# A change to a kernel

A Trainium2 kernel in raw Bass. Each change is traced through the code before it is run; then its result is given, and at the end why.

## The inputs

The reference program's inputs, by name, type and shape:

~~~text
x: float32 [3125, 128]
src: int32 [100000]
dst: int32 [100000]
edge_attr_64: float32 [100000, 64]
edge_type_16: int32 [100000]
L0_gnn_We1: float32 [320, 32]
L0_gnn_be1: float32 [32]
L0_gnn_We2: float32 [32, 128]
L0_gnn_be2: float32 [128]
L0_gnn_Wn1: float32 [256, 64]
L0_gnn_bn1: float32 [64]
L0_gnn_Wn2: float32 [64, 128]
L0_gnn_bn2: float32 [128]
L1_gnn_W: float32 [128, 128]
L1_gnn_a_src: float32 [4, 32]
L1_gnn_a_tgt: float32 [4, 32]
L2_gnn_W: float32 [128, 128]
L2_gnn_a_left: float32 [16, 8]
L2_gnn_a_right: float32 [16, 8]
L2_gnn_bias: float32 [128]
L3_gnn_bases: float32 [8, 128, 128]
L3_gnn_coefficients: float32 [16, 8]
L3_gnn_w_self: float32 [128, 128]
~~~

## The kernel

This version passes the check below. Parts that the changes do not touch are left out, as marked.

~~~python
import math
from contextlib import ExitStack
from itertools import chain
import concourse.bass as bass
from concourse import mybir
ALU = mybir.AluOpType
ACT = mybir.ActivationFunctionType
AX = mybir.AxisListType
F32 = mybir.dt.float32
I32 = mybir.dt.int32
BF16 = mybir.dt.bfloat16
SP, DVE, ACTE = mybir.EngineType.SP, mybir.EngineType.DVE, mybir.EngineType.Activation
F16 = mybir.dt.float16
P = 128
N_NODES = 3125
N_BINS = -(-N_NODES // P)
N_ROWS = N_BINS * P
FULL = N_NODES // P
LAST = N_NODES - FULL * P
D = 128
N_EDGES = 100000
SORT_P = 125
SORT_J = N_EDGES // SORT_P
TILES = 4
BLOCK = TILES * P
HALF_TILES = TILES // 2
HALF = HALF_TILES * P
N_HALVES = (N_EDGES + N_BINS * (HALF - 1)) // HALF
UNROLL = 16
GROUP = 8
WIDE = 2 * GROUP
N_BLOCKS = -(-N_HALVES // (2 * UNROLL)) * UNROLL
N_HALVES = 2 * N_BLOCKS
N_POS = N_BLOCKS * BLOCK
EDGE_D = 64
N_REL, N_BASES = 16, 8
HID1, HID2 = 32, 64
IN_D = EDGE_D + HID1
EPS = 1e-5
BIG = 1e30
DW = 4
# ... lines 42 to 46 left out
CHUNK = 5
# ... lines 48 to 56 left out
    for _ in extra:
# ... lines 58 to 76 left out
class Chain:
    def __init__(self, eng, sem):
        self.eng, self.sem, self.n = eng, sem, 0
    def do(self, ins):
        self.n += 1
        ins.then_inc(self.sem, 1)
        self.eng.wait_ge(self.sem, self.n)
class Core:
# ... lines 85 to 95 left out
    def ps(self, name, shape=(P, 512)):
        return self.ctx.enter_context(self.nc.psum_tensor(f"{self.tag}_ps_{name}", list(shape), F32))
# ... lines 98 to 104 left out
def constants(nc, g):
    with Core(nc, "con") as c:
# ... lines 107 to 109 left out
        def _(gp):
            ch = Chain(gp, s_c)
            ch.do(gp.memset(g.ident[:], 0.0))
            ch.do(gp.affine_select(out=g.ident[:], in_=g.ident[:], compare_op=ALU.not_equal, fill=1.0,
                                   base=0, pattern=[[-1, P]], channel_multiplier=1))
            ch.do(gp.memset(g.ones[:], 1.0))
            ch.do(gp.affine_select(out=g.earlier[:], in_=g.ones[:], compare_op=ALU.is_gt, fill=0.0,
                                   base=0, pattern=[[1, P]], channel_multiplier=-1))
# ... lines 118 to 149 left out
def bin_counts(v, sort, s_count, n):
    for a in range(N_BINS):
        if a >= len(sort.in_bin):
            v.wait_ge(s_count, n + a + 1 - len(sort.in_bin))
        v.tensor_scalar(sort.in_bin[a % len(sort.in_bin)], sort.bin_f[:], float(a), 0.0, ALU.is_equal, ALU.add,
                        accum_out=sort.counts[:, a:a + 1]).then_inc(s_count, 1)
        yield
def block_tables(v, ch, g, sort, turn, bins_i, bins_f, starts):
    s_row, s_col, s_past, s_tab = turn
    total = sort.p_total[:, 0:N_BINS]
    yield ch.do(v.tensor_single_scalar(sort.upto[:], total, float(HALF - 1), ALU.add))
    yield ch.do(v.tensor_copy(sort.blocks_i[:], sort.upto[:]))
    yield ch.do(v.tensor_single_scalar(sort.blocks_i[:], sort.blocks_i[:], HALF.bit_length() - 1,
                                       ALU.logical_shift_right))
    yield ch.do(v.tensor_copy(sort.blocks[:], sort.blocks_i[:]))
# ... lines 165 to 175 stand in the diff
    v.tensor_copy(sort.cols[:, 0:1], sort.p_total[0:N_BINS, P:P + 1])
    ch.do(v.tensor_copy(sort.cols[:, 1:2], sort.p_total[0:N_BINS, 2 * P:2 * P + 1]))
    blocks = g.iota_blocks[0:N_BINS, 0:N_HALVES]
    yield v.tensor_scalar(sort.past[:, 0, :], blocks, sort.cols[:, 0:1], None, ALU.is_ge)
    yield ch.do(v.tensor_scalar(sort.past[:, 1, :], blocks, sort.cols[:, 0:1], sort.cols[:, 1:2], ALU.is_ge, ALU.mult))
    v.sem_inc(s_past, 1)
    yield
    yield
    v.wait_ge(s_tab, 1)
    yield ch.do(v.tensor_single_scalar(bins_f[:], sort.p_pos[:, 0:N_HALVES], float(N_BINS - 1), ALU.min))
    yield v.tensor_copy(bins_i[:], bins_f[0:1, :])
    yield v.scalar_tensor_tensor(starts[:], g.iota_blocks[:, 0:N_HALVES], float(HALF), sort.p_tab[:, 0:N_HALVES],
                                 ALU.mult, ALU.add)
    yield ch.do(v.tensor_scalar(sort.none[:], sort.p_pos[:, 0:N_HALVES], float(N_BINS), float(N_POS),
                                ALU.is_ge, ALU.mult))
    yield ch.do(v.tensor_tensor(starts[:], starts[:], sort.none[:], ALU.add))
def table_turns(pe, g, sort, turn):
    s_row, s_col, s_past, s_tab = turn
    pe.wait_ge(s_row, 1)
    pe.transpose(sort.p_total[0:N_BINS, P:2 * P], sort.upto[:], g.ident[:])
    pe.transpose(sort.p_total[0:N_BINS, 2 * P:3 * P], sort.step[:], g.ident[:]).then_inc(s_col, 1)
def table_sums(pe, g, sort, turn):
    s_row, s_col, s_past, s_tab = turn
# ... lines 199 to 202 left out
def source_words(v, g, s_ord, s_res, s_src):
    def done(n):
        v.wait_ge(s_ord, n)
    v.tensor_tensor(g.X[:], g.X[:], g.H[:], ALU.add).then_inc(s_res, 1)
# ... lines 207 to 212 left out
    for bit in range(1, LEVELS):
        ins = v.tensor_single_scalar(p_i[:, bit:bit + 1], p_i[:, 0:1], bit, ALU.logical_shift_right)
    ins.then_inc(s_ord, 1)
# ... lines 216 to 223 left out
    v.tensor_scalar(g.sign[:, 0:LEVELS], g.sign[:, 0:LEVELS], -2.0, 1.0, ALU.mult, ALU.add).then_inc(s_ord, 1)
    done(6)
    v.tensor_single_scalar(g.less_sign[:], g.sign[:], -1.0, ALU.mult)
    v.tensor_tensor(g.turn_sign[:], g.sign[:, 0:LEVELS], g.sign[:, 1:LEVELS + 1], ALU.mult).then_inc(s_ord, 1)
    for _ in range(SRC_AT - 4):
# ... lines 229 to 236 left out
    v.scalar_tensor_tensor(dst_i, dst_i, float(N_REL), mixed_f, ALU.mult, ALU.add).then_inc(s_ord, 1)
# ... lines 238 to 240 left out
    v.tensor_single_scalar(real, src_i, float(P), ALU.add).then_inc(s_ord, 1)
# ... lines 242 to 255 left out
    counted.bin_f, counted.counts = mixed.bitcast(BF16)[:, 0:SORT_J], g.counts
# ... lines 257 to 267 left out
def relation_weights(v, g, s_in, s_wall):
    v.wait_ge(s_in, 32)
    per_base = g.coef[:].rearrange("p (r b) -> p r b", b=N_BASES)
    wide, n = [D, 4, D], 0
    for r in range(0, N_REL, 4):
        wall = g.wall[:, r:r + 4, :]
        for b in range(N_BASES):
            ge(v, s_wall, n)
            v.tensor_tensor(g.part[:] if b else wall, g.bases[:, b, :].unsqueeze(1).broadcast_to(wide),
                            per_base[:, r:r + 4, b:b + 1].broadcast_to(wide), ALU.mult).then_inc(s_wall, 1)
            n += 1
            yield
            if b:
                v.wait_ge(s_wall, n)
                v.tensor_tensor(wall, wall, g.part[:], ALU.add).then_inc(s_wall, 1)
                n += 1
                yield
def sort_rows(v, ch, here, there, width):
    size = 2
    while size <= width:
# ... lines 288 to 292 left out
        here, there = there, here
        step = half // 2
        while step:
# ... lines 296 to 298 left out
            here, there = there, here
# ... lines 300 to 313 left out
def ordered_rows(v, g, s_ord, n):
    here, there = g.words_in[:].bitcast(F32), g.words[:].bitcast(F32)
    size = 2
    while size <= WORDS:
        step = size // 2
        while step:
# ... lines 320 to 322 left out
            here, there, step = there, here, step // 2
# ... lines 324 to 329 left out
def merged_rows(v, g, s_mrg, s_swap):
    here, there = g.words[:].bitcast(F32), g.words_in[:].bitcast(F32)
# ... lines 332 to 334 left out
    for level in range(1, LEVELS + 1):
        for bit in range(level - 1, -1, -1):
# ... lines 337 to 344 left out
            v.tensor_scalar(turned, other, far, None, ALU.mult).then_inc(s_mrg, 1)
            n += 1
            v.wait_ge(s_mrg, n)
            v.scalar_tensor_tensor(there, here, own, turned, ALU.mult, ALU.min).then_inc(s_mrg, 1)
            n += 1
            here, there = there, here
        yield
        v.wait_ge(s_mrg, n)
        v.tensor_scalar(there, here, g.sign[:, 0:1], None, ALU.mult).then_inc(s_mrg, 1)
        n += 1
        here, there = there, here
        step = WORDS // 2
        while step:
# ... lines 358 to 361 left out
            here, there, step = there, here, step // 2
def swap_rows(sp, g, s_mrg, s_out, s_swap):
    here, there = g.words, g.words_in
    other = g.H[:].rearrange("p a f -> p (a f)")[:, 0:WORDS]
    n = 0
    for level in range(1, LEVELS + 1):
        for bit in range(level - 1, -1, -1):
            ge(sp, s_mrg, n)
            for mine, far in partners(2 ** bit):
                sp.dma_start(other[mine, :], here[far, :].bitcast(F32)).then_inc(s_swap, 16)
            n += 2
            here, there = there, here
        n += 1 + WORDS.bit_length() - 1
        if WORDS.bit_length() % 2:
            here, there = there, here
    sp.wait_ge(s_mrg, n)
    sp.dma_start(g.words_dram.rearrange("(p f) -> p f", p=P), here[:]).then_inc(s_out, 16)
    sp.wait_ge(s_out, 16)
# ... lines 380 to 386 stand in the diff
        ch.do(v.tensor_single_scalar(sort.in_bin[0], sort.bin_f[:], float(a), ALU.is_equal))
        ch.do(v.tensor_tensor_scan(sort.rank[:], sort.in_bin[0], sort.in_bin[0], 0.0, ALU.add, ALU.max))
        ins = v.scalar_tensor_tensor(sort.pick[:, a % PICKS, :], sort.rank[:], sort.base[0:SORT_P, a:a + 1],
                                     sort.in_bin[0], ALU.add, ALU.mult)
        ch.do(ins)
        v.sem_inc(s_pick, 1)
    v.wait_ge(s_pos, N_BINS)
    for n, half in enumerate(HALVES):
        ch.do(v.tensor_copy(pos_i[:, half], sort.p_place[n][0:SORT_P, 0:SORT_J // 2]))
def sum_bins(pe, g, sort, s_pick, s_pos):
    for a in range(N_BINS):
        pe.wait_ge(s_pick, a + 1)
        for n, half in enumerate(HALVES):
            mm = pe.matmul(sort.p_place[n][0:SORT_P, 0:SORT_J // 2], g.ident[0:SORT_P, 0:SORT_P],
                           sort.pick[:, a % PICKS, half], start=(a == 0), stop=(a == N_BINS - 1))
        mm.then_inc(s_pos, 1)
def as_blocks(rec_dram):
    return rec_dram.rearrange("(k p t) w -> p k (t w)", p=P, t=HALF_TILES)
def opening(nc, g, args, edges_dram, rec_d_dram):
    with Core(nc, "ord") as c:
        sort = Shared()
# ... lines 408 to 410 left out
        sort.bin_i = c.sb("bin_i", [SORT_P, SORT_J], I32)
        sort.bin_f, hot = c.sb("bin_f", [SORT_P, SORT_J], BF16), c.sb("hot", [SORT_P, SORT_J])
        sort.in_bin = [c.sb(f"in_bin{n}", [SORT_P, SORT_J], BF16)[:] for n in range(4)]
        sort.rank = c.sb("rank", [SORT_P, SORT_J], F16)
        pos_i = c.sb("pos_i", [SORT_P, SORT_J], I32)
        spare = c.sb("spare", [SORT_K, 12 * BLOCK + 1], I32)[:]
        mixed, tidy = (spare[:, n * BLOCK * DW:(n + 1) * BLOCK * DW].rearrange("p (e w) -> p e w", w=DW) for n in range(2))
        slots_a, slots_b, slot_no, aims = (spare[:, (8 + n) * BLOCK:(9 + n) * BLOCK] for n in range(4))
        row_base = spare[:, 12 * BLOCK:12 * BLOCK + 1].bitcast(F32)
        sort.pick = c.sb("pick", [SORT_P, PICKS, SORT_J])
        sort.counts = c.sb("counts", [SORT_P, N_BINS + 1])
        sort.blocks_i = c.sb("blocks_i", [P, N_BINS], I32)
        sort.blocks, sort.upto, sort.base, sort.step = (
            c.sb(n, [P, N_BINS]) for n in ("blocks", "upto", "base", "step"))
        sort.past, sort.none = c.sb("past", [N_BINS, 2, N_HALVES]), c.sb("none", [P, N_HALVES])
        sort.cols = c.sb("cols", [N_BINS, 2])
        bins_f = c.sb("bins_f", [P, N_HALVES])
        down = c.sb("down", [SORT_P, 1])
        recs = c.sb("recs", [SORT_P, SORT_J, DW], I32)
# ... lines 430 to 438 stand in the diff
                c.sem(n) for n in
                "dst src next z v cnt mm flag recs out emp em done sc id vu w0 upick upos node back aims tidy put "
                "slot mean std rstd h t tc m mc row count".split())
        turn, s_x = c.sems("turn", 4), c.sems("x", N_BINS // CHUNK)
        block = c.block()
        by_edge = "(p j) -> p j"
        chunks = [range(a, min(a + CHUNK, N_BINS)) for a in range(0, N_BINS, CHUNK)]
        groups = [range(a, min(a + 4, N_BINS)) for a in range(0, N_BINS, 4)]
        @block.sync
        def _(sp):
            first, loads = first_weights(g, args), weight_loads(g, args)
            sp.dma_start(dst_i[:], args["dst"].rearrange(by_edge, p=SORT_P)).then_inc(s_dst, 16)
            for bins in chunks:
                last = min(bins[-1] + 1, FULL)
                sp.dma_start(g.X[:, bins[0]:last, :], args["x"][bins[0] * P:last * P, :].rearrange(
                    "(a b) f -> b a f", b=P)).then_inc(s_x[bins[0] // CHUNK], 16)
            sp.wait_ge(s_z, 3)
            sp.dma_start(g.X[0:LAST, FULL, :], args["x"][FULL * P:N_NODES, :]).then_inc(s_x[-1], 16)
            sp.dma_start(next_i[0:SORT_P - 1, :],
                         args["dst"].rearrange(by_edge, p=SORT_P)[1:SORT_P, 0:1],
                         allow_slow_non_contiguous=True).then_inc(s_next, 16)
# ... lines 460 to 468 stand in the diff
                         recs[:].rearrange("p j w -> p (j w)")).then_inc(s_out, 16)
# ... lines 470 to 483 stand in the diff
                    sp.dma_start(mixed, rec_d_dram[blocks, :].rearrange("(k e) w -> k e w", e=BLOCK)
                                 ).then_inc(s_back, 16)
                    sp.wait_ge(s_back, 16 * (3 * n + 1))
                    sp.wait_ge(s_aims, n + 1)
                    sp.dma_start(g.rec_b_dram[blocks, :].rearrange("(k e) w -> k e w", e=BLOCK), tidy
                                 ).then_inc(s_back, 16)
                    sp.dma_start(g.dst_d_dram[blocks].rearrange("(k e) -> k e", e=BLOCK), aims).then_inc(s_back, 16)
                    sp.wait_ge(s_back, 16 * (3 * n + 3))
        @block.scalar
        def _(act):
            act.wait_ge(s_dst, 16)
            act.copy(dst_f, dst_i[:]).then_inc(s_recs, 1)
            for n, bins in enumerate(chunks):
                act.wait_ge(s_x[n], 16 if n + 1 < len(chunks) else 32)
                for a in bins:
                    ins = act.activation(g.H[:, a, :], g.X[:, a, :], ACT.Copy, accum_out=g.mu[:, a:a + 1])
                ins.then_inc(s_mean, 1)
                act.wait_ge(s_mean, 2 * n + 1)
                here = slice(bins[0], bins[-1] + 1)
                act.mul(g.mu[:, here], g.mu[:, here], -1.0 / D).then_inc(s_mean, 1)
                act.wait_ge(s_mean, 2 * n + 2)
                for a in bins:
# ... lines 506 to 537 stand in the diff
            for n, _ in enumerate(bin_counts(v, sort, s_count, 0)):
                if n == N_BINS - 6:
                    v.wait_ge(s_next, 16)
                    ch.do(v.tensor_copy(next_f[:], next_i[:]))
                    v.wait_ge(s_recs, 1)
# ... lines 543 to 558 stand in the diff
            v.tensor_scalar(g.node[:], bins_f[:], float(P), g.iota_p[:], ALU.mult, ALU.add)
# ... lines 560 to 570 stand in the diff
                v.wait_ge(s_slot, 2)
                for n in range(2):
                    v.wait_ge(s_back, 16 * (3 * n + 1))
                    s_u.do(v.tensor_single_scalar(slots_a, mixed[:, :, 1].bitcast(F32), float(4 * BLOCK * N_BINS), ALU.add))
                    s_u.do(v.tensor_single_scalar(slots_a, slots_a, 12, ALU.logical_shift_left))
                    s_u.do(v.tensor_tensor(slots_a, slots_a, slot_no, ALU.bitwise_or))
                    by_node = sort_rows(v, s_u, slots_a.bitcast(F32), slots_b.bitcast(F32), HALF).bitcast(I32)
                    s_u.do(v.tensor_single_scalar(slots_a, by_node, BLOCK - 1, ALU.bitwise_and))
                    s_u.do(v.tensor_scalar(slots_a, slots_a, row_base, float(n * SORT_K * BLOCK), ALU.add, ALU.add))
                    v.sem_inc(s_tidy, 1)
                    v.wait_ge(s_put, 16 * BLOCK * (n + 1))
                    v.tensor_copy(aims, tidy[:, :, 1].bitcast(F32)).then_inc(s_aims, 1)
                    v.wait_ge(s_back, 16 * (3 * n + 3))
        @block.tensor
        def _(pe):
            def turn_nodes(n):
                pe.wait_ge(s_h, n + 1)
                if n >= 2:
                    pe.wait_ge(s_tc, n - 1)
                bins = groups[n]
# ... lines 591 to 619 stand in the diff
            gp.iota(recs[:, :, 2], pattern=[[1, SORT_J]], base=0, channel_multiplier=SORT_J).then_inc(s_id, 1)
            gp.iota(recs[:, :, 3].bitcast(F32), pattern=[[1, SORT_J]], base=0, channel_multiplier=SORT_J,
                    allow_small_or_imprecise_dtypes=True).then_inc(s_id, 1)
            gp.memset(g.rec_d[:], 0).then_inc(s_emp, 1)
            gp.wait_ge(s_emp, 1)
            gp.memset(g.rec_d[:, :, 1:2].bitcast(F32), float(-2 * N_ROWS)).then_inc(s_emp, 1)
            gp.iota(g.words[:], pattern=[[1 << INDEX_BIT, WORDS]], base=0,
                    channel_multiplier=(WORDS // 4) << INDEX_BIT)
            gp.memset(g.acc[:], 0.0)
            gp.wait_ge(s_flag, 1)
            unsorted = gp.value_load(g.unsorted[0:1, 0:1], min_val=0, max_val=1)
            with gp.If(unsorted > 0):
                gp.wait_ge(s_done, 1)
                gp.wait_ge(s_em, 16)
                for j in range(SORT_J):
                    gp.indirect_dma_start(rec_d_dram, bass.IndirectOffsetOnAxis(pos_i[:, j:j + 1], axis=0),
                                          recs[:, j, :], None).then_inc(s_sc, 16)
                gp.iota(slot_no, pattern=[[1, BLOCK]], base=0, channel_multiplier=0).then_inc(s_slot, 1)
# ... lines 638 to 644 left out
def layer_norm(v, ch, g, s_var, s_std):
# ... lines 646 to 653 left out
    v.wait_ge(s_std, 1)
# ... lines 655 to 664 left out
def node_phase(nc, g, layer, tables):
    with Core(nc, f"n{layer}") as c:
        ht = c.sb("ht", [D, N_ROWS])
        wt = c.sb("wt", [D, D])
        p_t = [c.ps(f"t{i}") for i in range(2)]
        p_m = [c.ps(f"m{i}") for i in range(5)]
        s_var, s_std, s_h, s_v = c.sem("var"), c.sem("std"), c.sem("h"), c.sem("v")
        s_t, s_tc, s_w, s_wc, s_m, s_mc, s_tab = (c.sem(n) for n in ("t", "tc", "w", "wc", "m", "mc", "tab"))
        s_row, s_ma = c.sem("row"), c.sem("ma")
        groups = [range(a, min(a + 4, N_BINS)) for a in range(0, N_BINS, 4)]
        if layer in (1, 2):
            heads = 4 if layer == 1 else 8
            f = D // heads
            whole = c.sb("stage", [P, N_BINS, tables.shape[-1]])
            stage = whole[:, :, 0:heads * (f + 1)].rearrange("p a (h f) -> p a h f", h=heads)
        if layer == 3:
            ring = 3
            stage = c.sb("stage", [P, ring, N_REL * D])
# ... lines 683 to 685 left out
            sort.blocks, sort.upto, sort.step = (c.sb(n, [P, N_BINS]) for n in ("blocks", "upto", "step"))
            sort.past, sort.none = c.sb("past", [N_BINS, 2, N_HALVES]), c.sb("none", [P, N_HALVES])
            sort.cols = c.sb("cols", [N_BINS, 2])
            bins_f, first_s = c.sb("bins_f", [P, N_HALVES]), c.sb("first_s", [P, N_HALVES])
            sort.p_before, sort.p_total, sort.p_pos, sort.p_tab = None, c.ps("total"), p_t[0], p_t[1]
            s_cnt, turn = c.sem("cnt"), c.sems("turn", 4)
        block = c.block()
        @block.scalar
        def _(act):
            act.wait_ge(s_var, 1)
            act.activation(g.std[:], g.var[:], ACT.Sqrt).then_inc(s_std, 1)
            for n, bins in enumerate(groups):
                act.wait_ge(s_t, n + 1)
                act.copy(ht[:, bins[0] * P:(bins[-1] + 1) * P],
                         p_t[n % 2][:, 0:len(bins) * P]).then_inc(s_tc, 1)
            if layer in (1, 2):
                for a in range(N_BINS):
                    act.wait_ge(s_m, a + 1)
                    act.copy(stage[:, a, :, 0:f],
                             p_m[a % 4][:, 0:D].rearrange("p (h f) -> p h f", h=heads)).then_inc(s_mc, 1)
            if layer == 3:
                for a in range(N_BINS):
                    for part in (1, 3):
                        n = 5 * a + part
                        act.wait_ge(s_m, n + 1)
                        if part == 1 and a >= ring:
                            act.wait_ge(s_out[a % ring], 16 * (a // ring))
                        act.copy(stage[:, a % ring, (part - 1) * 512:part * 512], p_m[n % 5][:]).then_inc(s_ma, 1)
        @block.tensor
        def _(pe):
            if layer in (2, 3):
                pe.transpose(p_m[3][:, 0:D], (g.w2 if layer == 2 else g.w_self)[:], g.ident[:]).then_inc(s_w, 1)
            pe.wait_ge(s_h, 1)
            for n, bins in enumerate(groups):
                if n >= 2:
                    pe.wait_ge(s_tc, n - 1)
# ... lines 722 to 724 left out
                mm.then_inc(s_t, 1)
# ... lines 726 to 728 left out
            for a in range(N_BINS):
                pe.wait_ge(s_tc, a // 4 + 1)
                lhs = ht[:, a * P:(a + 1) * P]
                def out(parts):
                    nonlocal n_m
                    if layer == 3 and n_m >= 5:
# ... lines 735 to 737 left out
                        else:
                            pe.wait_ge(s_mc, 3 * a_ + part // 2 + 1)
                    if layer != 3 and n_m >= 4:
                        pe.wait_ge(s_mc, n_m - 3)
                    bank = p_m[n_m % (5 if layer == 3 else 4)]
                    for at, w in parts:
                        mm = pe.matmul(bank[:, at:at + w.shape[-1]], lhs, w, start=True, stop=True)
                    mm.then_inc(s_m, 1)
# ... lines 746 to 750 left out
                if layer == 3:
# ... lines 752 to 759 left out
                    if a == SUMS_AT:
                        pe.wait_ge(s_tc, len(groups))
                        table_sums(pe, g, sort, turn)
        @block.vector
        def _(v):
            ch = Chain(v, s_v)
            if layer in (2, 3):
                v.wait_ge(s_w, 1)
                v.tensor_copy(wt[:], p_m[3][:, 0:D]).then_inc(s_wc, 1)
            layer_norm(v, ch, g, s_var, s_std)
            v.sem_inc(s_h, 1)
            if layer == 1:
                v.memset(stage[:, :, :, f], 1.0)
            if layer in (1, 2):
                for side in range(2):
# ... lines 775 to 779 left out
                    for a in range(N_BINS):
                        if side == 0:
                            v.wait_ge(s_mc, a + 1)
                        ins = v.tensor_tensor(prod[:, a], stage[:, a, :, 0:f], a_row, ALU.mult)
# ... lines 784 to 789 left out
            if layer == 3:
                tables_s = source_tables(v, ch, g, sort, turn, bins_f, first_s, s_cnt)
                for a in range(N_BINS):
                    if a:
                        next(tables_s, None)
                    for part in (0, 2, 4):
                        n = 5 * a + part
                        v.wait_ge(s_m, n + 1)
                        if part == 0:
                            v.tensor_tensor(g.X[:, a, :], g.X[:, a, :], p_m[n % 5][:, 0:D],
                                            ALU.add).then_inc(s_mc, 1)
# ... lines 801 to 803 left out
                        v.tensor_copy(stage[:, a % ring, (part - 1) * 512:part * 512],
                                      p_m[n % 5][:]).then_inc(s_mc, 1)
# ... lines 806 to 808 left out
        def _(sp):
            if layer == 3:
                rows = tables.rearrange("(a n r) f -> a n (r f)", a=N_BINS, n=P)
                for a in range(N_BINS):
                    sp.wait_ge(s_mc, 3 * a + 3)
                    sp.wait_ge(s_ma, 2 * a + 2)
                    sp.dma_start(rows[a], stage[:, a % ring, :]).then_inc(s_out[a % ring], 16)
                for n in range(ring):
                    sp.wait_ge(s_out[n], 16 * len(range(n, N_BINS, ring)))
            else:
                sp.wait_ge(s_tab, 1)
                sp.dma_start(tables.rearrange("(a n) f -> n a f", a=N_BINS), whole[:]).then_inc(s_row, 16)
                sp.wait_ge(s_row, 16)
# ... lines 822 to 838 left out
def gather_stages(act, gp, rec, words, index, rows, tables, s_ix, s_g, s_tick, s_free, ring=UNROLL):
    per = 16 * TILES * len(rows)
    def lay(k, q, b):
        ge(act, s_g[b], q * per)
        for n, w in enumerate(words):
            ins = act.copy(index[b][:, n, :], rec[:, bass.ds(k * TILES, TILES), w])
        ins.then_inc(s_ix, 1)
    def gather(k, q, b):
# ... lines 847 to 849 left out
        for n in range(len(rows)):
            for t in range(TILES):
                gp.indirect_dma_start(rows[n][b][:, t, :], None, tables[n],
                                      bass.IndirectOffsetOnAxis(index[b][:, n, t:t + 1], axis=0)).then_inc(s_g[b], 16)
    return lay, gather
def edge_mlp(nc, g, args, edge_attr, edges_dram, rec_d_dram):
    with Core(nc, "mlp") as c:
        hot = [c.sb(f"hot{b}", [P, TILES, P]) for b in range(RING)]
        index = [c.sb(f"index{b}", [P, 2, TILES], I32) for b in range(UNROLL)]
# ... lines 859 to 884 left out
        def _(gp):
# ... lines 886 to 895 left out
        def _(sp):
# ... lines 897 to 900 left out
            def load_run(k, q, b):
# ... lines 902 to 904 left out
                for h, start in halves(k, b):
# ... lines 906 to 911 left out
                    sp.dma_start(row[b][:, tiles, 0:EDGE_D],
                                 edge_attr[bass.ds(start, HALF), :].rearrange("(p t) f -> p t f", p=P)
                                 ).then_inc(s_e[b], 16 * HALF_TILES)
# ... lines 915 to 924 left out
            def load_source(k, q, b):
                if isinstance(k, int) and k == SRC_AT:
                    sp.wait_ge(s_res, 1)
                    for tile, key in zip(g.source, ("src", "dst", "type")):
                        sp.dma_start(tile, args[key].rearrange("(p j) -> p j", p=SORT_P)).then_inc(s_src, 16)
# ... lines 930 to 935 left out
        def _(act):
# ... lines 937 to 941 left out
            def turned(k, q, b):
                act.wait_ge(s_turn, k + 1)
                ge(act, s_h1, k - 1)
                act.copy(row_t[b % 2][:], p_row[0:IN_D, :]).then_inc(s_turned, 1)
# ... lines 946 to 949 left out
            def em_relu(k, q, b):
                act.wait_ge(s_em, k + 1)
                ge(act, s_h2, k - 1)
                act.activation(em[b % 2][:].rearrange("p (h f) -> p h f", h=2), p_em, ACT.Relu,
                               bias=g.be2[:]).then_inc(s_emr, 1)
# ... lines 955 to 960 left out
        def _(pe):
            pe.wait_ge(s_init, 2)
            def turn(k, q, b):
# ... lines 964 to 1029 left out
        def _(v):
# ... lines 1031 to 1037 left out
            def localize(k, q, b):
# ... lines 1039 to 1042 left out
                first, shift = (n[:, bass.ds(2 * k, 2)].unsqueeze(2).broadcast_to(both) for n in (g.first, g.shift))
# ... lines 1044 to 1049 left out
            def make_hot_t(k, q, b):
                v.wait_ge(s_aim[b], 32 * (q + 1))
                ge(v, s_q, k - (RING - 1))
                for h in range(2):
                    ins = aimed(v, g, hot_t[b % RING], aim[b], k, h)
# ... lines 1055 to 1061 left out
            def bring_dst(k, q, b):
                ge(v, s_q, k - (RING - 1))
                tick(v, s_tick)
                for h, a in dst_bins(k, b):
                    ins = v.tensor_copy(dst[b % RING][:, h:h + 1, :], g.dst0[:, bass.ds(a, 1), :])
# ... lines 1067 to 1077 left out
RING = 4
# ... lines 1079 to 1084 left out
def add_sum(nc, v, g, bin_of, p_sum, width, ring, s_sum, s_acc, s_tick):
    bins = halves_of(nc, DVE, bin_of, N_BINS - 1)
    def fn(k, q, b):
        bank = p_sum if ring == 1 else p_sum[b % ring]
# ... lines 1089 to 1096 left out
def finish(nc, g, layer, out=None):
    with Core(nc, f"f{layer}") as c:
# ... lines 1099 to 1101 left out
        def _(v):
            ch = Chain(v, s_v)
            if layer in (1, 2):
# ... lines 1105 to 1111 left out
                for a in range(N_BINS):
                    ins = v.tensor_tensor(tmp[:, a], acc[:, a, :, 0:f],
# ... lines 1114 to 1127 left out
        if out is not None:
            @block.sync
            def _(sp):
# ... lines 1131 to 1134 left out
def relation_sum(nc, g):
    with Core(nc, "rel") as c:
        hot = [c.sb(f"hot{b}", [P, TILES, P]) for b in range(UNROLL)]
        word = [c.sb(f"word{b}", [P, TILES], I32) for b in range(UNROLL)]
        index = [c.sb(f"index{b}", [P, 1, TILES], I32) for b in range(UNROLL)]
# ... lines 1140 to 1149 left out
        def _(sp):
# ... lines 1151 to 1160 left out
        def _(gp):
# ... lines 1162 to 1164 left out
        def _(pe):
# ... lines 1166 to 1175 left out
        def _(v):
# ... lines 1177 to 1195 left out
def softmax_sum(nc, g, args):
    H, f = 4, D // 4
    W = H * (f + 1)
    ROW = W + H
    LANES = GROUP * H
    cells = [P, GROUP, TILES, H]
    with Core(nc, "gat") as c:
        rows = c.sb("row", [P, WIDE, TILES, ROW])
        index = [c.sb(f"index{b}", [P, 1, TILES], I32) for b in range(WIDE)]
# ... lines 1205 to 1217 left out
        p_t, p_iota, p_wgt = c.ps("t"), c.ps("iota"), c.ps("wgt")
# ... lines 1219 to 1236 left out
        def at_end(fn):
            def stage(k, q, b):
# ... lines 1239 to 1242 left out
        def _(gp):
# ... lines 1244 to 1246 left out
        def _(sp):
# ... lines 1248 to 1267 left out
        def _(act):
            lay = gather_stages(act, None, *io, WIDE)[0]
            act.wait_ge(s_init, 4)
            bins = halves_of(nc, ACTE, g.bin_d, N_BINS - 1)
            def bring_tgt(k, q, b):
                ge(act, s_t, k - (WIDE - 1))
                tick(act, s_tick)
                for h, a in bins(k, b):
                    ins = act.copy(tgt[b][:, h:h + 1, :], g.tgt[:, bass.ds(a, 1), 0:H])
                ins.then_inc(s_tgt, 1)
            def bring_local(k, n, b, q):
                ge(act, s_lane, n - 1)
                here = g.rec_d[:, bass.ds((k - (GROUP - 1)) * TILES, GROUP * TILES), 1].bitcast(F32).rearrange(
# ... lines 1281 to 1285 left out
            def to_lanes(k, n, b, q):
                act.wait_ge(s_lane, n + 1)
                ge(act, s_top, n)
                for bank, to in ((p_loc, lane_loc), (p_e, lane_e)):
                    ins = act.copy(in_lane(to), bank[0:LANES, :].rearrange("l (h t p) -> l h t p", h=2, p=P))
# ... lines 1291 to 1309 left out
        def _(pe):
# ... lines 1311 to 1350 left out
        def _(v):
# ... lines 1352 to 1358 left out
            def make_hot_t(k, q, b):
                v.wait_ge(s_aim[b % RING], 32 * (4 * q + b // RING + 1))
                ge(v, s_t, k - (RING - 1))
                for h in range(2):
                    ins = aimed(v, g, hot_t[b % RING], aim[b % RING], k, h)
# ... lines 1364 to 1392 left out
            def subtract(k, n, b, q):
# ... lines 1394 to 1406 left out
            def fades(k, n, b, q):
# ... lines 1408 to 1411 left out
                for h in range(H):
                    ins = v.tensor_tensor_scan(most[:, 1:2 * GROUP + 1, h], keep, mine[:, :, h], most[:, 0:1, h],
# ... lines 1414 to 1445 left out
def attention_sum(nc, g, args):
    heads, f = 8, D // 8
    W, T = heads * (f + 1), heads
    with Core(nc, "att") as c:
        hot = [c.sb(f"hot{b}", [P, TILES, P]) for b in range(UNROLL)]
        index = [c.sb(f"index{b}", [P, 1, TILES], I32) for b in range(UNROLL)]
# ... lines 1452 to 1456 left out
        p_t = [c.ps(f"t{b}") for b in range(2)]
# ... lines 1458 to 1461 left out
        (s_ix, s_init, s_hot, s_turn, s_turned, s_tgt, s_t, s_read, s_val, s_wgt, s_msg, s_sum, s_acc) = (
            c.sem(n) for n in "ix init hot turn turned tgt t read val wgt msg sum acc".split())
# ... lines 1464 to 1557 left out
        g.ident, g.ones, g.earlier = sb("ident", [P, P]), sb("ones", [P, P]), sb("earlier", [P, P])
        g.iota, g.iota_blocks = sb("iota", [P, P]), sb("iota_blocks", [P, N_HALVES])
        g.rec_d = sb("rec_d", [P, N_POS // P, DW], I32)
        g.bin_d, g.bin_s = sb("bin_d", [1, N_HALVES], I32), sb("bin_s", [1, N_HALVES], I32)
        rec_d_dram = dram("rec_d_dram", [N_POS, DW], I32)
# ... lines 1563 to 1570 left out
        g.first, g.shift = sb("first", [P, N_HALVES]), sb("shift", [P, N_HALVES])
        g.wall = sb("wall", [D, N_REL, D])
        edges_dram = dram("edges_dram", [N_EDGES, DW], I32)
        g.X = sb("X", [P, N_BINS, D])
        g.w0 = sb("w0", [D, P])
        g.we1_row = sb("we1_row", [IN_D, HID1])
        g.we2, g.wn1_msg = sb("we2", [IN_D, D]), sb("wn1_msg", [D, 64])
        g.wn2, g.bn2, g.be2, g.bias0 = sb("wn2", [P, D]), sb("bn2", [P, D]), sb("be2", [P, 1]), sb("bias0", [P, P])
# ... lines 1579 to 1581 left out
        g.p_i, g.counts = sb("p_i", [P, LEVELS], I32), sb("counts_s", [SORT_P, N_BINS])
        g.H, g.TMP = sb("H", [P, N_BINS, D]), sb("TMP", [P, N_BINS, D])
        g.mu, g.var, g.std = (sb(n, [P, N_BINS]) for n in ("mu", "var", "std"))
        g.acc = sb("acc", [P, N_BINS, 136])
        g.den, g.tgt = sb("den", [P, N_BINS, 8]), sb("tgt", [P, N_BINS, 8])
        g.dst0 = g.TMP[:, :, 0:IN_D]
        g.tab0, g.tab1, g.tab2 = dram("tab0", [N_ROWS, 32]), dram("tab1", [N_ROWS, 136]), dram("tab2", [N_ROWS, 136])
# ... lines 1589 to 1609 left out
def kernel(**inputs):
# ... lines 1611 to 1616 left out
    for short, name in _INS.items():
        a = _np.ascontiguousarray(inputs[name])
        arrays[f"in_{name}"] = a
        args[short] = nc.dram_tensor(f"in_{name}", a.shape, _mybir.dt.from_np(a.dtype), kind="ExternalInput").ap()
# ... lines 1621 to 1624 left out
~~~

## The check

Each version is built for the chip and then run in the instruction-level simulator with its race detector on. The run must end, and the outputs must be finite and agree with the reference within bounds. A version can fail by a data race, a semaphore race, a deadlock, NaN or inf, wrong values, a read of memory that it has not written, or a refusal by the build. The simulator fills memory that was never written with NaN and refuses most reads of bytes that still belong to an earlier tile.

## Change 1, to the kernel above

~~~diff
--- before.py
+++ after.py
@@ -165,11 +165,6 @@
     yield ch.do(v.tensor_tensor_scan(sort.upto[:], sort.blocks[:], sort.blocks[:], 0.0, ALU.add, ALU.max))
     ch.do(v.scalar_tensor_tensor(sort.step[:], sort.blocks[:], float(-HALF), total, ALU.mult, ALU.add))
     yield v.sem_inc(s_row, 1)
-    if sort.p_before is not None:
-        ch.do(v.tensor_tensor(sort.base[:], sort.upto[:], sort.blocks[:], ALU.subtract))
-        ch.do(v.tensor_scalar(sort.base[:], sort.base[:], float(HALF), -1.0, ALU.mult, ALU.add))
-        ch.do(v.tensor_tensor(sort.base[0:SORT_P, :], sort.base[0:SORT_P, :], sort.p_before[0:SORT_P, 0:N_BINS],
-                              ALU.add))
     yield
     yield
     v.wait_ge(s_col, 1)
@@ -380,7 +375,12 @@
 HALVES = [slice(n * SORT_J // 2, (n + 1) * SORT_J // 2) for n in range(2)]
 PICKS = 2
 SORT_K = N_BLOCKS // 2
-def positions(v, ch, sort, pos_i, s_pick, s_pos):
+def positions(v, ch, sort, pos_i, s_mm, s_pick, s_pos):
+    v.wait_ge(s_mm, 2)
+    ch.do(v.tensor_tensor(sort.base[:], sort.upto[:], sort.blocks[:], ALU.subtract))
+    ch.do(v.tensor_scalar(sort.base[:], sort.base[:], float(HALF), -1.0, ALU.mult, ALU.add))
+    ch.do(v.tensor_tensor(sort.base[0:SORT_P, :], sort.base[0:SORT_P, :], sort.p_before[0:SORT_P, 0:N_BINS],
+                          ALU.add))
     for a in range(N_BINS):
         if a >= PICKS:
             v.wait_ge(s_pos, a - PICKS + 1)
@@ -430,9 +430,10 @@
         dst_f = recs[:, :, 1].bitcast(F32)
         ht, stage = c.sb("ht", [D, N_ROWS]), c.sb("stage", [P, N_BINS, HID1])
         eps = c.sb("eps", [P, 1])
-        sort.p_pos, sort.p_before, sort.p_total, sort.p_tab = (c.ps(n) for n in ("pos", "before", "total", "tab"))
+        sort.p_pos, sort.p_total, sort.p_tab = (c.ps(n) for n in ("pos", "total", "tab"))
         sort.p_place = [sort.p_pos, sort.p_tab]
-        p_t, p_m = [c.ps(f"t{n}") for n in range(2)], [c.ps(f"m{n}") for n in range(2)]
+        p_t, p_m = [c.ps(f"t{n}") for n in range(2)], [c.ps(f"m{n}") for n in range(3)]
+        sort.p_before = p_t[0]
         s_dst, s_src, s_next, s_z, s_v, s_cnt, s_mm, s_flag, s_recs, s_out, s_emp, s_em, s_done, s_sc, s_id, s_vu, \
             s_w0, s_upick, s_upos, s_node, s_back, s_aims, s_tidy, s_put, s_slot, s_mean, s_std, s_rstd, s_h, s_t, \
             s_tc, s_m, s_mc, s_row, s_count = (
@@ -460,9 +461,6 @@
             sp.dma_start(src_i[:], args["src"].rearrange(by_edge, p=SORT_P)).then_inc(s_src, 16)
             for tile, array in first:
                 sp.dma_start(tile, array).then_inc(s_w0, 16)
-            sp.wait_ge(s_emp, 2)
-            sp.dma_start(as_blocks(rec_d_dram), g.rec_d[:].rearrange("p (k t) w -> p k (t w)", t=HALF_TILES)
-                         ).then_inc(s_em, 16)
             sp.wait_ge(s_recs, 2)
             sp.wait_ge(s_id, 2)
             sp.dma_start(edges_dram.rearrange("(p j) w -> p (j w)", p=SORT_P),
@@ -470,14 +468,19 @@
             for tile, array in loads:
                 sp.dma_start(tile, array).then_inc(s_node, 16)
             sp.wait_ge(s_out, 16)
-            sp.wait_ge(s_em, 16)
-            sp.wait_ge(s_mc, len(groups))
-            sp.dma_start(g.tab0.rearrange("(a n) f -> n a f", a=N_BINS), stage[:]).then_inc(s_row, 16)
+            table = g.tab0.rearrange("(a n) f -> n a f", a=N_BINS)
+            for n in (3, len(groups) - 1):
+                bins = slice(0 if n == 3 else 16, groups[n][-1] + 1)
+                sp.wait_ge(s_mc, n + 1)
+                sp.dma_start(table[:, bins, :], stage[:, bins, :]).then_inc(s_row, 16)
             sp.wait_ge(s_node, 16 * len(loads))
-            sp.wait_ge(s_row, 16)
+            sp.wait_ge(s_row, 32)
             sp.wait_ge(s_flag, 1)
             unsorted = sp.value_load(g.unsorted[0:1, 0:1], min_val=0, max_val=1)
             with sp.If(unsorted > 0):
+                sp.wait_ge(s_emp, 2)
+                sp.dma_start(as_blocks(rec_d_dram), g.rec_d[:].rearrange("p (k t) w -> p k (t w)", t=HALF_TILES)
+                             ).then_inc(s_em, 16)
                 sp.wait_ge(s_sc, 16 * SORT_J)
                 for n in range(2):
                     blocks = slice(n * SORT_K * BLOCK, (n + 1) * SORT_K * BLOCK)
@@ -506,32 +509,28 @@
                     ins = act.activation(g.TMP[:, a, :], g.X[:, a, :], ACT.Square, bias=g.mu[:, a:a + 1],
                                          accum_out=g.var[:, a:a + 1])
             ins.then_inc(s_std, 1)
+            act.wait_ge(s_std, 1)
+            act.activation(g.std[:], g.var[:], ACT.Sqrt, scale=1.0 / D, bias=eps[:]).then_inc(s_std, 1)
             act.wait_ge(s_src, 16)
             act.copy(recs[:, :, 0], src_i[:]).then_inc(s_recs, 1)
-            act.wait_ge(s_std, 1)
-            act.activation(g.std[:], g.var[:], ACT.Sqrt, scale=1.0 / D, bias=eps[:]).then_inc(s_std, 1)
             act.wait_ge(s_rstd, 2)
-            for bins in groups:
-                for a in bins:
-                    ins = act.activation(g.H[:, a, :], g.X[:, a, :], ACT.Relu, bias=g.std[:, a:a + 1],
-                                         scale=g.var[:, a:a + 1])
-                ins.then_inc(s_h, 1)
-            for n, bins in enumerate(groups):
-                act.wait_ge(s_t, n + 1)
-                act.copy(ht[:, bins[0] * P:(bins[-1] + 1) * P], p_t[n % 2][:, 0:len(bins) * P]).then_inc(s_tc, 1)
-            for n, bins in enumerate(groups):
-                act.wait_ge(s_m, n + 1)
-                made = p_m[n % 2][:, 0:len(bins) * P].rearrange("p (a f) -> p a f", f=P)
-                here = slice(bins[0], bins[-1] + 1)
-                act.copy(stage[:, here, :], made[:, :, 0:HID1])
-                act.copy(g.dst0[:, here, :], made[:, :, HID1:P]).then_inc(s_mc, 1)
+            for n in range(len(groups) + 1):
+                if n < len(groups):
+                    for a in groups[n]:
+                        ins = act.activation(g.H[:, a, :], g.X[:, a, :], ACT.Relu, bias=g.std[:, a:a + 1],
+                                             scale=g.var[:, a:a + 1])
+                    ins.then_inc(s_h, 1)
+                if n:
+                    bins = groups[n - 1]
+                    act.wait_ge(s_t, n)
+                    act.copy(ht[:, bins[0] * P:(bins[-1] + 1) * P],
+                             p_t[(n - 1) % 2][:, 0:len(bins) * P]).then_inc(s_tc, 1)
         @block.vector
         def _(v):
             ch = Chain(v, s_v)
             v.memset(next_i[:], N_NODES).then_inc(s_z, 1)
             v.memset(g.X[:, FULL, :], 0.0).then_inc(s_z, 1)
             v.memset(eps[:], EPS)
-            v.memset(g.bias0[:, 0:HID1], 0.0)
             v.tensor_copy(g.we1_row[EDGE_D:IN_D, :], g.ident[EDGE_D:IN_D, EDGE_D:IN_D]).then_inc(s_z, 1)
             v.wait_ge(s_dst, 16)
             bin_numbers(v, ch, sort, dst_i)
@@ -543,16 +542,26 @@
                     v.tensor_tensor(hot[:, 0:SORT_J - 1], dst_f[:, 0:SORT_J - 1], dst_f[:, 1:SORT_J], ALU.is_gt)
                     ch.do(v.tensor_tensor(hot[:, SORT_J - 1:SORT_J], dst_f[:, SORT_J - 1:SORT_J], next_f[:], ALU.is_gt))
                     ch.do(v.tensor_reduce(down[:], hot[:], AX.X, ALU.max))
+                    v.wait_ge(s_std, 2)
+                    v.reciprocal(g.var[:], g.std[:]).then_inc(s_rstd, 1)
+                    v.wait_ge(s_rstd, 1)
+                    v.tensor_tensor(g.std[:], g.mu[:], g.var[:], ALU.mult).then_inc(s_rstd, 1)
             v.wait_ge(s_count, N_BINS)
             ch.do(v.tensor_copy(sort.counts[:, N_BINS:N_BINS + 1], down[:]))
             v.sem_inc(s_cnt, 1)
-            v.wait_ge(s_std, 2)
-            v.reciprocal(g.var[:], g.std[:]).then_inc(s_rstd, 1)
-            v.wait_ge(s_rstd, 1)
-            v.tensor_tensor(g.std[:], g.mu[:], g.var[:], ALU.mult).then_inc(s_rstd, 1)
-            v.wait_ge(s_mm, 2)
-            for _ in block_tables(v, ch, g, sort, turn, g.bin_d, bins_f, g.first):
-                pass
+            def keep_nodes(n):
+                bins = groups[n]
+                here, wide = slice(bins[0], bins[-1] + 1), [P, len(bins), IN_D]
+                made = p_m[n % 3][:, 0:len(bins) * P].rearrange("p (a f) -> p a f", f=P)
+                v.wait_ge(s_m, n + 1)
+                v.tensor_copy(stage[:, here, :], made[:, :, 0:HID1])
+                v.tensor_tensor(g.dst0[:, here, :], made[:, :, HID1:P],
+                                g.bias0[:, HID1:P].unsqueeze(1).broadcast_to(wide), ALU.add).then_inc(s_mc, 1)
+            v.wait_ge(s_w0, 80)
+            v.wait_ge(s_mm, 1)
+            for n, _ in enumerate(block_tables(v, ch, g, sort, turn, g.bin_d, bins_f, g.first)):
+                if n in (6, 10, 13):
+                    keep_nodes((n - 4) // 3 if n < 13 else 2)
             v.tensor_scalar(g.shift[:], bins_f[:], float(-P), 1.0, ALU.mult, ALU.add)
             v.memset(g.keep[:, 0:1], 0.0)
             v.tensor_tensor(g.keep[:, 1:N_HALVES], bins_f[:, 1:N_HALVES], bins_f[:, 0:N_HALVES - 1], ALU.is_equal)
@@ -560,11 +569,13 @@
             ch.do(v.tensor_single_scalar(sort.none[0:1, :], g.first[0:1, :], float(N_EDGES - HALF), ALU.min))
             v.tensor_copy(g.start[:], sort.none[0:1, :])
             ch.do(v.tensor_single_scalar(g.unsorted[:], sort.p_total[0:1, N_BINS:N_BINS + 1], 1.0, ALU.min))
+            for n in range(3, len(groups)):
+                keep_nodes(n)
             v.sem_inc(s_flag, 1)
             unsorted = v.value_load(g.unsorted[0:1, 0:1], min_val=0, max_val=1)
             with v.If(unsorted > 0):
                 s_u = Chain(v, s_vu)
-                positions(v, s_u, sort, pos_i, s_upick, s_upos)
+                positions(v, s_u, sort, pos_i, s_mm, s_upick, s_upos)
                 v.wait_ge(s_out, 16)
                 s_u.do(v.memset(recs[:, :, 3:4].bitcast(F32), float(2 * N_POS)))
                 v.sem_inc(s_done, 1)
@@ -591,29 +602,37 @@
                 for a in bins:
                     mm = pe.transpose(p_t[n % 2][:, (a - bins[0]) * P:(a - bins[0] + 1) * P], g.H[:, a, :], g.ident[:])
                 mm.then_inc(s_t, 1)
+            def send_nodes(n):
+                pe.wait_ge(s_tc, n + 1)
+                if n >= 3:
+                    pe.wait_ge(s_mc, n - 2)
+                bins = groups[n]
+                for a in bins:
+                    mm = pe.matmul(p_m[n % 3][:, (a - bins[0]) * P:(a - bins[0] + 1) * P],
+                                   ht[:, a * P:(a + 1) * P], g.w0[:], start=True, stop=True)
+                mm.then_inc(s_m, 1)
+            pe.wait_ge(s_w0, 80)
+            turn_nodes(0)
+            turn_nodes(1)
+            send_nodes(0)
             pe.wait_ge(s_cnt, 1)
-            pe.matmul(sort.p_before[:, 0:N_BINS + 1], g.earlier[0:SORT_P, :], sort.counts[:],
-                      start=True, stop=True).then_inc(s_mm, 1)
             pe.matmul(sort.p_total[:, 0:N_BINS + 1], g.ones[0:SORT_P, :], sort.counts[:],
                       start=True, stop=True).then_inc(s_mm, 1)
+            turn_nodes(2)
             table_turns(pe, g, sort, turn)
-            turn_nodes(0)
+            send_nodes(1)
+            turn_nodes(3)
             table_sums(pe, g, sort, turn)
-            for n in range(1, len(groups)):
-                turn_nodes(n)
-            pe.wait_ge(s_w0, 80)
-            for n, bins in enumerate(groups):
-                pe.wait_ge(s_tc, n + 1)
-                if n >= 2:
-                    pe.wait_ge(s_mc, n - 1)
-                for a in bins:
-                    bank = p_m[n % 2][:, (a - bins[0]) * P:(a - bins[0] + 1) * P]
-                    pe.matmul(bank, g.ones[0:1, :], g.bias0[0:1, :], start=True, stop=False)
-                    mm = pe.matmul(bank, ht[:, a * P:(a + 1) * P], g.w0[:], start=False, stop=True)
-                mm.then_inc(s_m, 1)
+            for n in range(2, len(groups)):
+                send_nodes(n)
+                if n + 2 < len(groups):
+                    turn_nodes(n + 2)
             pe.wait_ge(s_flag, 1)
             unsorted = pe.value_load(g.unsorted[0:1, 0:1], min_val=0, max_val=1)
             with pe.If(unsorted > 0):
+                pe.wait_ge(s_tc, len(groups))
+                pe.matmul(sort.p_before[:, 0:N_BINS + 1], g.earlier[0:SORT_P, :], sort.counts[:],
+                          start=True, stop=True).then_inc(s_mm, 1)
                 sum_bins(pe, g, sort, s_upick, s_upos)
         @block.gpsimd
         def _(gp):
~~~

### Trace

1. The diff, in order.
 - `block_tables` loses the `p_before` block.
 - `positions` takes `s_mm` and computes `sort.base` there after `s_mm` >= 2.
 - PSUM: `p_before` becomes `p_t[0]`, and `p_m` grows to 3 banks.
 - sync: the `rec_d_dram` fill moves into the `If`. `tab0` is stored in two DMAs, and `s_row` now goes to 32.
 - scalar: Sqrt moves ahead of the `src` copy, Relu and `ht` copies are interleaved, and the copies out of `p_m` are removed.
 - vector: `g.std`/`g.var` work moves to count step 19. The `bias0` memset goes. `keep_nodes` writes `stage` and `g.dst0` and increments `s_mc`.
 - tensor: `send_nodes` is interleaved with the table work. The bias matmul is removed, and the `p_before` matmul moves into the `If`.

2. PSUM space. The `ord` core names pos, total, tab, t0, t1, m0, m1 and m2. That is 8 tiles of [128, 512] fp32, 2 KiB each, which equals the 8 banks the Trainium skill's PSUM page gives. It fits.

3. Constants. N_BINS = 25, FULL = 24 and LAST = 53. `groups` has 7 entries: bins 0-3, 4-7, 8-11, 12-15, 16-19, 20-23, 24. N_HALVES = 416.

4. Can the moved reciprocal block for ever? Vector at count step 25 - 6 = 19 waits `s_std` >= 2. Scalar reaches the Sqrt after the `x` loads, and the last of these needs `s_z` >= 3. The three `s_z` increments come before the vector's counts. The Sqrt no longer sits behind `s_src`. `s_recs` >= 1 comes from scalar's first copy. The wait is met. The reciprocal overwrites `g.var` only after the Sqrt has read it, and the next op waits `s_rstd` >= 1. Closed.

5. Do tensor and scalar interleave without a cycle? Scalar: Relu 0, Relu 1, then `s_t` >= 1 and copy 0, Relu 2, `s_t` >= 2 and copy 1, and so on. Tensor: `turn_nodes(0)` and `(1)` need `s_h` 1 and 2, and `send_nodes(0)` needs `s_tc` >= 1, all available. `turn_nodes(2)` needs `s_h` 3 and `s_tc` 1. `table_turns` needs `s_row`. `send_nodes(1)` needs `s_tc` 2, `turn_nodes(3)` needs `s_h` 4 and `s_tc` 2. Each is produced by scalar without needing a later tensor instruction.

6. Where do the `keep_nodes` calls land? The yields of `block_tables` numbered from 0 are: upto 0, blocks_i 1, shift 2, blocks 3, scan 4, `yield v.sem_inc(s_row, 1)` 5, bare yields 6 and 7. After `s_col` and the two `cols` copies come past[0] 8 and past[1] 9. Then `v.sem_inc(s_past, 1)` and bare yields 10 and 11. After `s_tab` come bins_f 12, bins_i 13, starts 14, none 15, starts 16. So all three indices 6, 10 and 13 occur.

7. Which groups do they name? The call is `keep_nodes((n - 4) // 3 if n < 13 else 2)`.
 - n = 6: (6 - 4) // 3 = 0.
 - n = 10: (10 - 4) // 3 = 6 // 3 = 2.
 - n = 13: 2.
 The later loop `for n in range(3, len(groups))` gives 3, 4, 5, 6. The sequence is 0, 2, 2, 3, 4, 5, 6. Group 1, bins 4 to 7, is never named.

8. Does the skipped group cause a hang instead? At n = 10 vector waits `s_m` >= 3. Tensor needs `s_past`, already incremented before yield 10, for `table_sums`, then `send_nodes(2)` needs `s_tc` >= 3 and has no `s_mc` wait. Scalar gives `s_tc` 3 after `turn_nodes(2)`, so `s_m` reaches 3. `s_mc` becomes 2 at yield 10 and 3 at yield 13. `send_nodes(3)` needs 1, `(4)` needs 2, `(5)` needs 3, and `(6)` needs 4, which comes from `keep_nodes(3)`. Seven increments are made in total, so sync's waits for 4 and 7 are both met. No deadlock.

9. Does the repeated read of `p_m[2]` race? `send_nodes(5)` rewrites that bank and waits `s_mc` >= 3, which is the second `keep_nodes(2)`. `send_nodes(4)` rewrites `p_m[1]`, which no instruction had read. `send_nodes(3)` rewrites `p_m[0]` after `s_mc` >= 1, set by `keep_nodes(0)`. `p_t[0]` as `p_before` is written after `s_tc` >= 7. No race is found there.

10. Who writes `stage[:, 4:8, :]`? The tile is `c.sb("stage", [P, N_BINS, HID1])`. The old writer was scalar's `act.copy(stage[:, here, :], ...)`, now removed. The only new writer is `keep_nodes`, with slices 0:4, 8:12 twice, 12:16, 16:20, 20:24 and 24:25. Nothing printed writes 4:8.

11. Who reads it? Sync, for n = 3, waits `s_mc` >= 4 and sends `stage[:, 0:16, :]` to `tab0`. Those bins' 512 node rows therefore carry never-written bytes, which the simulator fills with NaN. `tab0` is the table the edge MLP gathers source rows from, and its rows are 32 wide. Its gather lines are partly left out, but `g.tab0` is [N_ROWS, 32] and has no other visible writer.

12. `g.dst0[:, 4:8, :]` is a view of `g.TMP`, and scalar wrote squares there, so that half is finite but wrong: destination terms for nodes 512 to 1023 are squares of `x`. This is also unconditional, yet hidden by the NaN.

13. Remaining places. `keep_nodes` adds `g.bias0[:, HID1:P]` on all partitions, where the matmul used row 0 alone. The load of `bias0` is in `first_weights`, which is left out, so whether all rows are filled cannot be settled. The operand mix is one PSUM and one SBUF input on VectorE, which is legal. The `s_w0` >= 80 wait stands before it. In `positions`, `base` reads `upto`, `blocks` and `p_before` after `s_mm` >= 2, and `s_em` is still waited by gpsimd inside the `If`.

14. Weighing. The order of semaphores holds and the banks fit, so build, race and hang are unlikely to come first. The skipped group 1 is certain on every schedule: `stage` bins 4 to 7 go out unwritten to `tab0`. The forecast is that NaN from those bytes appears on the way to the output. A direct refusal of an unwritten read is the near alternative, and plain wrong values come after both.

Verdict before the run: it produces NaN or inf (chance of passing: 3 in 100).

### Result

The version read memory that it had not written, or went out of bounds.

~~~text
RuntimeError: Attempt to read data for sbuf tensor ord_stage (id: 82) accessed memory that's partially uninitialized
~~~

## Trying a fix

Step 7 found this fault and step 10 its bytes: the uninitialized part of `ord_stage` is bins 4 to 7, read by sync's first `tab0` store. Mapping yields 6, 10, 13 to groups 0, 1, 2 writes them and also mends step 12's `g.dst0`.

~~~diff
--- before.py
+++ after.py
@@ -562,5 +562,5 @@
             for n, _ in enumerate(block_tables(v, ch, g, sort, turn, g.bin_d, bins_f, g.first)):
                 if n in (6, 10, 13):
-                    keep_nodes((n - 4) // 3 if n < 13 else 2)
+                    keep_nodes((n - 6) // 3)
             v.tensor_scalar(g.shift[:], bins_f[:], float(-P), 1.0, ALU.mult, ALU.add)
             v.memset(g.keep[:, 0:1], 0.0)
~~~

The index gives 0 // 3 = 0, 4 // 3 = 1 and 7 // 3 = 2, so with the later loop each of the seven groups is kept once and `s_mc` still reaches 7. At yield 10 the wait is `s_m` >= 2, from `send_nodes(1)`, which precedes `table_sums`, so no cycle appears. The risk left is the unprinted load of `g.bias0`: should it fill row 0 only, the new add would fail. The tile's [P, P] shape makes that unlikely. Chance of passing: 90 in 100.

The patched version passed the check.

The pass confirms that the three calls and the later loop cover all seven groups and that the waits fit; the patched version was not run on a chip. The patch cures the fault with one changed line, adds no order and gives up no part of the change. The forecast guessed at the left-out load of `g.bias0`; the pass eases that doubt only for the simulator. The [P, P] shape was no evidence: the tile had it before the change too, when the matmul read row 0 alone. No printed line shows another place to mend.

## Why change 1 failed

The deciding rule, that memory must be written before it is read, comes from the check. Before the change, scalar's `for n, bins in enumerate(groups)` wrote `stage` once for each group. `s_mc` counts calls, not groups, so its waits do not guard against a missing group.

A chip would compute wrong values (not run): 512 rows of `tab0` and `g.dst0[:, 4:8, :]` would not hold the projection.

The trace in hindsight. The cause was right, but the predicted kind of failure was not: NaN was forecast, and the simulator refused the read first. Step 7 decided it, with steps 10 and 11 following it to the DMA.

Step 14 ranks "NaN from those bytes" above "a direct refusal of an unwritten read"; the refusal came first. Step 12 says "squares of `x`" and "hidden by the NaN". The code squares with `bias=g.mu[:, a:a + 1]` after the scaling by `-1.0 / D`, so these are centred squares, and the refused read stopped the run. Step 5 says "Each is produced by scalar", yet `s_row` comes from vector.

Steps 8, on `table_sums`, and 13, on loading `bias0`, rested on left-out lines; the patched version's pass eases both only for the simulator.

To carry over. When a loop over groups is replaced by calls at chosen yield numbers, evaluate the index expression at every chosen number and check that no group is missing and that a repeated call does not let the count stand for a group not yet written. A semaphore that counts calls can reach its target with a group missing.
